# A change to a kernel

A Trainium2 kernel in Tile. Each change is traced through the code before it is run; then its result is given, and at the end why.

## The inputs

The reference program's inputs, by name, type and shape:

~~~text
x: float32 [2, 1024, 256]
ctx_768: float32 [2, 77, 192]
L0_attn_Wq: float32 [256, 256]
L0_attn_Wk: float32 [256, 256]
L0_attn_Wv: float32 [256, 256]
L0_attn_Wo: float32 [256, 256]
L0_attn_last_k_init: float32 [63, 16, 16]
L0_attn_last_v_init: float32 [63, 16, 16]
L0_xattn_w_q: float32 [256, 1024]
L0_xattn_w_k: float32 [192, 1024]
L0_xattn_w_v: float32 [192, 1024]
L0_xattn_w_out: float32 [1024, 256]
L0_xattn_b_out: float32 [256]
L0_ffn_shared_w1: float32 [256, 1024]
L0_ffn_shared_b1: float32 [1024]
L0_ffn_shared_w2: float32 [1024, 256]
L0_ffn_shared_b2: float32 [256]
L0_ffn_router_w: float32 [256, 8]
L0_ffn_router_b: float32 [8]
L0_ffn_exp_w1: float32 [8, 256, 1024]
L0_ffn_exp_b1: float32 [8, 1024]
L0_ffn_exp_w2: float32 [8, 1024, 256]
L0_ffn_exp_b2: float32 [8, 256]
~~~

## The kernel

This version passes the check below. Parts that the changes do not touch are left out, as marked.

~~~python
import heapq
from contextlib import ExitStack
import einops
import numpy as np
import concourse.bass as bass
import concourse.tile as tile
from concourse import mybir
from concourse._compat import with_exitstack
F32 = mybir.dt.float32
F16 = mybir.dt.float16
BF16 = mybir.dt.bfloat16
I32 = mybir.dt.int32
AF = mybir.ActivationFunctionType
ALU = mybir.AluOpType
AX = mybir.AxisListType
PSUM = bass.MemoryType.PSUM
DRAM = bass.MemoryType.DRAM
ET = mybir.EngineType
B = 2
L = 1024
D = 256
T = B * L
H = 16
DH = 16
NP = H // 2
U = 8
UB = U // B
TU = T // U
TT = TU // 128
XH = 16
XD = 64
NC_ = 77
CD = 192
NR = XH * NC_
NCHK = (NR + 127) // 128
FF = 1024
NE = 8
NT = T // 128
NSLOT = (2 * T + NE * 127) // 128
EPS = 1e-5
S_X = 256.0
S_W = 64.0
S_Q = 16.0
S_P = 1024.0
S_O = 16.0
S_A = 64.0
S_XP = 4096.0
S_G = 16.0
PSTAGS = {"a": 3, "b": 2, "c": 3}
class _Val:
    def __init__(self):
        self.v = None
class _Root:
    def __init__(self, plan, name, shape, dtype, pool=None, tag=None, bufs=1, ap=None):
        self.plan, self.name, self.shape, self.dtype = plan, name, list(shape), dtype
        self.pool, self.tag, self.bufs, self.ap = pool, tag or name, bufs, ap
        self.writes, self.reads, self.base, self.ops = [], [], [], []
    def real(self):
        if self.ap is None:
            self.ap = self.pool.p.tile(self.shape, self.dtype, tag=self.tag, name=self.name, bufs=self.bufs)
        return self.ap
class _Lazy:
    def __init__(self, root, shape, chain=()):
        self.root, self.shape, self.chain = root, tuple(shape), chain
    @property
    def dtype(self):
        return self.root.dtype
    def _new(self, shape, step):
        return _Lazy(self.root, shape, self.chain + (step,))
# ... lines 70 to 83 left out
    def rearrange(self, pat, **kw):
        d = np.broadcast_to(np.int8(0), self.shape)
        return self._new(einops.rearrange(d, pat, **kw).shape, ("rearrange", pat, kw))
    def unsqueeze(self, ax):
        s = list(self.shape)
        s.insert(ax, 1)
        return self._new(s, ("unsqueeze", ax))
    def to_broadcast(self, shape):
        return self._new(shape, ("to_broadcast", shape))
    def bitcast(self, dt):
        return self._new(self.shape, ("bitcast", dt))
    def real(self):
        a = self.root.real()
        for st in self.chain:
            if st[0] == "get":
                a = a[tuple(bass.ds(x.v, 1) if isinstance(x, _Val) else x for x in st[1])]
            elif st[0] == "rearrange":
                a = a.rearrange(st[1], **st[2])
            else:
                a = getattr(a, st[0])(*st[1:])
        return a
class _Off:
    def __init__(self, ap):
        self.ap = ap
def _free(a):
    n = 1
    for s in a.shape[1:]:
        n *= s
    return n
def _real(a):
    if isinstance(a, _Lazy):
        return a.real()
    if isinstance(a, _Off):
        return bass.IndirectOffsetOnAxis(ap=a.ap.real(), axis=0)
    return a
class _Op:
    __slots__ = ("i", "eng", "cost", "lat", "deps", "roots", "calls", "prio", "func", "succ", "ndep", "start", "end", "stage", "meth")
    def __init__(self, i, eng):
        self.i, self.eng, self.cost, self.lat = i, eng, 0.0, 0.0
        self.deps, self.roots, self.calls = set(), [], []
        self.func, self.succ, self.ndep, self.start, self.end = None, [], 0, 0.0, 0.0
        self.stage, self.meth = None, None
class _Eng:
    def __init__(self, plan, name):
        self._p, self._n = plan, name
    def __getattr__(self, m):
        def call(*a, **k):
            return self._p.record(self._n, m, a, k)
        return call
class _Pool:
    def __init__(self, plan, op=None):
        self.plan, self.p, self.op, self.roots, self.n = plan, None, op, [], 0
    def tile(self, shape, dtype, name, tag=None, bufs=1):
        r = _Root(self.plan, name, shape, dtype, self, tag, BUFS.get(tag, bufs))
        self.roots.append(r)
        return _Lazy(r, shape)
_TABLE = {AF.Exp: 0, AF.Gelu: 1}
def _lat(a, b):
    if a == b:
        return 0.9 if a == "SP" else 0.06
    return {("ACT", "PE"): 0.31, ("PE", "ACT"): 0.27, ("ACT", "DVE"): 0.15, ("POOL", "ACT"): 0.07}.get((a, b), 0.2)
class _Plan:
    def __init__(self, tc):
        self.tc, self.nc = tc, tc.nc
        self.ops, self.group_, self.pool_ops = [], None, []
        self.stage, self.span_ = None, None
    def pool(self, name, **kw):
        cm = ExitStack()
        p = _Pool(self)
        def enter():
            p.p = cm.enter_context(self.tc.tile_pool(name=name, bufs=1, **kw))
        p.op = self._boundary(enter, ())
        p.close = lambda: self._boundary(cm.close, p.roots)
        return p
    def _boundary(self, fn, roots):
        o = self._op("NONE")
        if self.pool_ops:
            o.deps.add(self.pool_ops[-1].i)
        for r in roots:
            o.deps.update(r.ops)
        o.calls.append(fn)
        self.pool_ops.append(o)
        return o
    def span(self, stage, t0, t1):
        if self.span_:
            i0, a, b = self.span_
            n = len(self.ops) - i0
            for j in range(n):
                self.ops[i0 + j].prio = a + (b - a) * j / n
        self.stage, self.span_ = stage, (len(self.ops), t0, t1)
    def _op(self, eng):
        o = _Op(len(self.ops), eng)
        o.prio = 0.0
        self.ops.append(o)
        return o
    def external(self, ap, name):
        return _Lazy(_Root(self, name, ap.shape, ap.dtype, ap=ap), ap.shape)
    def group(self):
        return _Group(self)
    def _access(self, o, reads, writes):
# ... lines 184 to 193 left out
        for r in writes:
            if r.reads:
                r.base = r.reads + r.writes
                r.writes, r.reads = [], []
            o.deps.update(r.base)
            if o.i not in r.writes[-1:]:
                r.writes.append(o.i)
        o.deps.discard(o.i)
    def record(self, eng, m, a, k):
        ins, outs = [], []
        if m == "value_load":
            outs_, ins_ = [], [a[1]]
        else:
            outs_ = [k["out"]] if "out" in k else [a[0]]
            if k.get("accum_out") is not None:
                outs_.append(k["accum_out"])
            rest = list(a) if "out" in k else list(a[1:])
            rest += [v for n, v in k.items() if n not in ("out", "accum_out")]
            ins_ = [x.ap if isinstance(x, _Off) else x for x in rest]
            if m == "matmul" and k.get("start") is False:
                ins_.append(outs_[0])
# ... lines 215 to 217 left out
        lo = [x for x in outs_ if isinstance(x, _Lazy)]
        o = self.group_ if self.group_ is not None else self._op(eng)
        if o.eng is None:
            o.eng = eng
# ... lines 222 to 225 left out
        o.stage, o.meth = self.stage, m
        self._cost(o, eng, m, a, k, outs_[0] if outs_ else None, [x for x in ins_ if isinstance(x, (_Lazy, bass.AP))])
        nc = self.nc
        e = {"PE": nc.tensor, "ACT": nc.scalar, "DVE": nc.vector, "POOL": nc.gpsimd, "SP": nc.sync}[eng]
        if m == "value_load":
            val, src, kw = a[0], a[1], k
            def go():
                val.v = nc.values_load(src.real(), **kw)
        else:
            def go():
                after = k.get("after")
                kk = {n: _real(v) for n, v in k.items() if n != "after"}
                r = getattr(e, m)(*[_real(v) for v in a], **kk)
                if after is not None:
                    after(r)
                return r
        o.calls.append(go)
        return o
    def _cost(self, o, eng, m, a, k, out, ins):
        n = _free(out) if out is not None else 0
        ps = any(isinstance(x, _Lazy) and x.root.pool is not None and x.root.tag in PSTAGS for x in ins)
        if m == "value_load":
            o.cost += 0.1
        elif eng == "PE":
            if m == "transpose":
                c = TRC
            else:
                f32 = k["lhsT"].dtype == F32
                c = (max(n, 128) / 2.4 * 4 if f32 else max(n, 56) / 2.4) / 1000 + 0.003
            o.cost += c
        elif eng == "ACT":
            c = ((50 if ps else 92) + 0.833 * n) / 1000
            if isinstance(k.get("bias"), _Lazy):
                c += 0.093
# ... lines 260 to 275 left out
        elif m == "dma_start":
            o.cost += 0.5
            nb = 1
            for s in out.shape:
                nb *= s
            o.lat += 2.4 + nb * (2 if out.dtype in (F16, BF16) else 4) / 250e3
        else:
            if m == "tensor_reduce":
                n = _free(ins[0])
            o.cost += (180 + (1.0 if m in ("memset", "iota") else 2.2) * n) / 1000
    def schedule(self):
        ops = self.ops
# ... lines 288 to 296 left out
        order, t = [], 0.0
        free = {e: 0.0 for e in ("PE", "ACT", "DVE", "POOL", "SP", "NONE")}
        ready = {e: [] for e in free}
        pend, done = [], []
# ... lines 301 to 305 left out
        def fits(o):
            for r in o.roots:
                if r.pool is not None and r not in placed:
                    key = (r.pool, r.tag)
                    need = sum(1 for q in o.roots if q.pool is r.pool and q.tag == r.tag and q not in placed)
                    if live.get(key, 0) + need > r.bufs:
                        return False
            return True
        while n < len(ops):
            progress = True
            while progress:
                progress = False
                for e in free:
# ... lines 319 to 321 left out
                    while ready[e]:
                        pr, i = heapq.heappop(ready[e])
                        o = ops[i]
                        if fits(o) and not (o.func == 1 and self.exp_left):
                            pick = o
                            break
                        skipped.append((pr, i))
                        if len(skipped) > 400:
                            break
# ... lines 331 to 334 left out
                    o = pick
                    progress = True
                    n += 1
                    c = o.cost
# ... lines 339 to 353 left out
                    for q in o.succ:
                        lat = 0.0 if e == "NONE" else o.lat + _lat(e, ops[q].eng)
                        heapq.heappush(pend, (t + c + lat, q))
            if n >= len(ops):
                break
            cand = [x for x in (done[0][0] if done else None, pend[0][0] if pend else None) if x is not None]
            cand += [f for e, f in free.items() if f > t + 1e-9 and ready[e]]
            if not cand:
# ... lines 362 to 380 left out
    def issue(self):
        self.span(None, 0, 0)
        self.exp_left = sum(1 for o in self.ops if o.func == 0)
        for o in self.schedule():
            for c in o.calls:
                c()
class _Group:
    def __init__(self, plan):
        self.plan = plan
    def __enter__(self):
        self.plan.group_ = self.plan._op(None)
        return self.plan.group_
    def __exit__(self, *a):
        self.plan.group_ = None
        return False
PER = 30
SPANS = {"init": (0, 20), "qkv": (-30, 0), "prep": (10, 80), "sload": (150, 200), "self": (30, 60), "cross": (80, 110),
         "norm": (108, 115), "route": (320, 330), "shared": (320, 400), "moe": (400, 630)}
TRC = 0.056
BUFS = {}
@with_exitstack
def tile_decoder_layer(ctx: ExitStack, tc: tile.TileContext, x, wqT, wkT, wvT, woP, kin, vin, ctxT,
# ... lines 403 to 405 left out
    V, A, G, PE, SP = (_Eng(pl, n) for n in ("DVE", "ACT", "POOL", "PE", "SP"))
    ld = SP.dma_start
    out = pl.external(out, "out")
    dram = pl.pool("dram", space=DRAM)
    ps = pl.pool("ps", space=PSUM)
    cp = pl.pool("cp")
    def bank(name, tag):
        return ps.tile([128, 512], F32, tag=tag, name=name, bufs=PSTAGS[tag])
    def split(hi, lo, src, scale):
        A.activation(hi, src, AF.Copy, scale=scale)
        V.scalar_tensor_tensor(lo, src, scale, hi, ALU.mult, ALU.subtract)
    def span(name, u=0):
        t0, t1 = SPANS[name]
        pl.span(f"{name}{u}", t0 + PER * u, t1 + PER * u)
    span("init")
    PASS = ((0, 0), (0, 1), (1, 0))
    def mm3(p, lhsT, rhs, n, before=(), deps=()):
        with pl.group() as o:
            o.deps.update(d.i for d in deps)
            for r in before:
                o.deps.update(r.root.reads or r.root.base)
            i = 0
            for k in range(n):
                for a, b in PASS:
                    PE.matmul(p, lhsT=lhsT(k, a), rhs=rhs(k, b), start=(i == 0), stop=(i == 3 * n - 1))
                    i += 1
    ident = cp.tile([128, 128], F32, name="ident")
    G.memset(ident, 0.0)
    G.affine_select(ident, ident, [[-1, 128]], ALU.not_equal, 1.0, base=0, channel_multiplier=1)
    identb = cp.tile([128, 128], BF16, name="identb")
    V.tensor_copy(identb, ident)
    mhalf = cp.tile([128, 16], F32, name="mhalf")
    G.memset(mhalf, -0.5)
    lg = cp.tile([128, NT, NE], F32, name="lg")
    x2d = [dram.tile([128, TT, D], F32, name=f"x2d{u}") for u in range(U)]
    x3td = [dram.tile([128, 2, 2, TU], F16, name=f"x3td{u}") for u in range(U)]
    xnd = dram.tile([T + 128, D], F32, name="xnd")
    info = dram.tile([128 * NSLOT, 2], F32, name="info")
    sp = pl.pool("sp", side="right")
    s1 = sp.tile([128, 2, 2, FF], F16, name="s1")
    s2 = sp.tile([128, 2, 8, D], F16, name="s2")
    sb1 = sp.tile([128, 8], F32, name="sb1")
    sb2b = sp.tile([128, D], F32, name="sb2b")
    def load_split(src, hi, lo, name, shape):
        st = sp.tile(shape, F32, tag="wst", name=name, bufs=4)
        ld(out=st, in_=src)
        split(hi, lo, st, S_W)
    def load_ffn(w1, w2, hi1, lo1, hi2, lo2, name):
        for k in range(2):
            for n in range(2):
                ns = slice(n * 512, (n + 1) * 512)
                load_split(w1[k * 128:(k + 1) * 128, ns], hi1[:, k, ns], lo1[:, k, ns], f"{name}1{k}{n}", [128, 512])
        for q in range(4):
            load_split(w2[q * 256:(q + 1) * 256, :].rearrange("(f p) d -> p f d", p=128),
                       hi2[:, q * 2:q * 2 + 2, :], lo2[:, q * 2:q * 2 + 2, :], f"{name}2{q}", [128, 2, D])
    wp = pl.pool("wp")
    pa = pl.pool("pa")
    pb = pl.pool("pb")
    pr = pl.pool("pr", side="right")
    xu = {}
    def load_x(u):
        xu[u] = []
        for t in range(TT):
            xt = pa.tile([128, D], F32, tag="x", name=f"x{u}_{t}", bufs=8)
            r = u * TU + t * 128
            ld(out=xt, in_=x[r:r + 128, :])
            xu[u].append(xt)
    load_x(0)
    wq_s, wk_s, wv_s, wo_s = [
        (wp.tile([128, 2, D], F16, name=n + "h"), wp.tile([128, 2, D], F16, name=n + "l"))
        for n in ("wq", "wk", "wv", "wo")
    ]
    for i, (w, (hi, lo)) in enumerate(((wkT, wk_s), (wqT, wq_s), (wvT, wv_s))):
        st = pr.tile([128, 2, D], F32, tag="wst0", name=f"wst{i}", bufs=2)
        ld(out=st, in_=w.rearrange("(k p) o -> p k o", p=128))
        split(hi, lo, st, S_W)
    kis = pr.tile([128, 2, 64], F32, name="kis")
    ld(out=kis, in_=kin.rearrange("(m p) j -> p m j", p=128))
    kih = wp.tile([128, 2, 2, 64], F16, name="kih")
    split(kih[:, 0], kih[:, 1], kis, S_Q)
    vis = pr.tile([64, D], F32, name="vis")
    ld(out=vis, in_=vin)
    vini = wp.tile([64, 2, NP, 33], F16, name="vini")
    V.memset(vini[:, 0, :, 32:33], S_Q)
    V.memset(vini[:, 1, :, 32:33], 0.0)
    split(vini[:, 0, :, 0:32], vini[:, 1, :, 0:32], vis.rearrange("p (a b) -> p a b", a=NP), S_Q)
    qs = [pa.tile([128, NP, TU // 64, 2, 64], F16, name=f"qs{i}") for i in range(2)]
    ks = [pa.tile([128, NP, TU + 64], F16, name=f"ks{i}") for i in range(2)]
    va = [[pa.tile([128, 2, NP, 33], F16, name=f"va{i}_{t}") for t in range(TT)] for i in range(2)]
    vs = [[pa.tile([128, 2, NP, 33], F16, name=f"vs{i}_{t}") for t in range(TT)] for i in range(2)]
    for i in range(2):
        G.memset(qs[i][0:64, :, :, 1, :], 0.0)
        G.memset(qs[i][64:128, :, :, 0, :], 0.0)
        for t in range(TT):
            V.memset(va[i][t][:, 0, :, 32:33], S_Q)
            V.memset(va[i][t][:, 1, :, 32:33], 0.0)
    mask = wp.tile([128, 4, 128], BF16, name="mask")
    V.memset(mask, 0.0)
    for par in range(2):
        m = mask[par * 64:(par + 1) * 64]
        G.affine_select(m, m, [[0, 4], [1, 128]], ALU.is_ge, -1e30, base=-1, channel_multiplier=-1)
        G.affine_select(m, m, [[0, 4], [-1, 128]], ALU.is_ge, -1e30, base=64, channel_multiplier=1)
    qd = [dram.tile([2, D, TU], F16, name=f"qd{u}") for u in range(U)]
    def layernorm(xt, name):
        st = pa.tile([128, TT, 6], F32, tag="lnst", name=name + "st", bufs=3)
        mv = pa.tile([128, TT, 2], F32, tag="lnmv", name=name + "mv", bufs=3)
        for t in range(TT):
            V.bn_stats(st[:, t, :], xt[t])
            V.bn_aggr(mv[:, t, :], st[:, t, :])
        ve = pa.tile([128, TT], F32, tag="lnve", name=name + "ve", bufs=3)
        G.tensor_scalar(ve, mv[:, :, 1], EPS, None, ALU.add)
        r = pa.tile([128, TT], F32, tag="lnr", name=name + "r", bufs=3)
        G.tensor_tensor(r, ve, mhalf[:, 0:TT], ALU.pow)
        q = pa.tile([128, TT], F32, tag="lnq", name=name + "q", bufs=3)
        V.tensor_tensor(q, r, r, ALU.mult)
        V.scalar_tensor_tensor(q, q, -0.5, ve, ALU.mult, ALU.mult)
        V.scalar_tensor_tensor(r, q, 1.5, r, ALU.add, ALU.mult)
        xn = []
        for t in range(TT):
            n = pa.tile([128, D], F32, tag="xn", name=f"{name}xn{t}", bufs=5)
            V.tensor_scalar(n, xt[t], mv[:, t, 0:1], r[:, t:t + 1], ALU.subtract, ALU.mult)
            xn.append(n)
        return xn
    def transposed(xn, name):
        p = bank(name + "p", "c")
        with pl.group():
            for k in range(2):
                PE.transpose(p[:, k * 128:(k + 1) * 128], xn[:, k * 128:(k + 1) * 128], ident)
        xT = pa.tile([128, 2, 2, 128], F16, tag="xT", name=name, bufs=4)
        pv = p[:, :256].rearrange("p (k q) -> p k q", k=2)
        split(xT[:, 0], xT[:, 1], pv, S_X)
        return xT
    def stage_qkv(u):
        hb = u % UB
        xn = layernorm(xu[u], f"a{u}")
        xT = pa.tile([128, 2, 2, TU], F16, tag="xnT", name=f"aT{u}", bufs=2)
        p = bank(f"aTp{u}", "c")
        with pl.group():
            for k in range(2):
                for t in range(TT):
                    PE.transpose(p[:, k * TU + t * 128:k * TU + (t + 1) * 128], xn[t][:, k * 128:(k + 1) * 128], ident)
        split(xT[:, 0], xT[:, 1], p.rearrange("p (k q) -> p k q", k=2), S_X)
        tq, tk = qs[u % 2], ks[u % 2]
        for nm, w in (("k", wk_s), ("q", wq_s)):
            st = pa.tile([128, 2, 2, TU], F16, tag=nm + "st", name=f"{nm}st{u}", bufs=2)
            p = bank(f"{nm}p{u}", "c")
            for m in range(2):
                mm3(p[:, m * TU:(m + 1) * TU], lambda k, a: w[a][:, k, m * 128:(m + 1) * 128],
                    lambda k, b: xT[:, b, k, :], 2)
            split(st[:, 0], st[:, 1], p.rearrange("p (m q) -> p m q", m=2), S_Q / (S_W * S_X))
            for m in range(2):
                if nm == "q":
                    ld(out=qd[u][:, m * 128:(m + 1) * 128, :].rearrange("h p t -> p h t"), in_=st[:, :, m, :])
                    for r in range(4):
                        base = m * 64 + r * 16
                        ld(out=tq[base:base + 16, :, :, m, :],
                           in_=qd[u][r // 2, m * 128:(m + 1) * 128].rearrange(
                               "(d a) (k t) -> d (a k) t", d=DH, t=64))
                else:
                    for r in range(4):
                        base = m * 64 + r * 16
                        ld(out=tk[base:base + 16, :, 64:], in_=st[:, r % 2, m, :])
                        if hb == 0:
                            ld(out=tk[base:base + 16, :, 0:64], in_=kih[:, r % 2, m, :])
            if nm == "k" and hb > 0:
                ld(out=tk[:, :, 0:64], in_=ks[(u - 1) % 2][:, :, TU:])
        cv, cs = va[u % 2], vs[u % 2]
        for t in range(TT):
            p = bank(f"vp{u}{t}", "c")
            mm3(p[:, :D], lambda k, a: xT[:, a, k, t * 128:(t + 1) * 128], lambda k, b: wv_s[b][:, k, :], 2,
                before=(cv[t],))
            pv = p[:, :D].rearrange("p (a b) -> p a b", a=NP)
            split(cv[t][:, 0, :, 0:32], cv[t][:, 1, :, 0:32], pv, S_Q / (S_W * S_X))
            ld(out=cs[t][64:128], in_=cv[t][0:64])
            if t > 0:
                ld(out=cs[t][0:64], in_=cv[t - 1][64:128])
            elif hb == 0:
                ld(out=cs[t][0:64], in_=vini)
            else:
                ld(out=cs[t][0:64], in_=va[(u - 1) % 2][TT - 1][64:128])
    span("qkv", 0)
    stage_qkv(0)
    span("prep")
    st = pr.tile([128, 2, D], F32, tag="wst0", name="wst3", bufs=2)
    ld(out=st, in_=woP.rearrange("(k p) o -> p k o", p=128))
    split(wo_s[0], wo_s[1], st, S_W)
    rw_s = (wp.tile([128, 2, NE], F16, name="rwh"), wp.tile([128, 2, NE], F16, name="rwl"))
    rst = pr.tile([128, 2, NE], F32, name="rst")
    ld(out=rst, in_=rw.rearrange("(k p) e -> p k e", p=128))
    split(rw_s[0], rw_s[1], rst, S_W)
    a_hi = [wp.tile([128, 2, NR], F16, name=f"a_hi{b}") for b in range(B)]
    a_lo = [wp.tile([128, 2, NR], F16, name=f"a_lo{b}") for b in range(B)]
    vw = [[wp.tile([128, NCHK, D], F16, name=f"vw{b}{hl}") for hl in range(2)] for b in range(B)]
    cst = pr.tile([96, 2, 2 * NC_], F32, name="cst")
    ld(out=cst, in_=ctxT.rearrange("(k p) j -> p k j", p=96))
    wks = pr.tile([96, 2, XH * XD], F32, name="wks")
    ld(out=wks, in_=xwk.rearrange("(k p) j -> p k j", p=96))
    wqs = pr.tile([128, 8, D], F32, name="wqs")
    ld(out=wqs, in_=xwqT.rearrange("(m p) c -> p m c", p=128))
    wvs = pr.tile([96, 2, XH * XD], F32, tag="wks", name="wvs")
    ld(out=wvs, in_=xwv.rearrange("(k p) j -> p k j", p=96))
    wos = pr.tile([128, 8, D], F32, tag="wqs", name="wos")
    ld(out=wos, in_=xwo.rearrange("(m p) c -> p m c", p=128))
    vwd = [[dram.tile([NR, D], F16, name=f"vwd{b}{hl}") for hl in range(2)] for b in range(B)]
    kt = [pr.tile([128, 2 * NC_], F32, name=f"kt{m}") for m in range(8)]
    vt = [pr.tile([128, 2 * NC_], F32, tag=f"kt{m}", name=f"vt{m}") for m in range(8)]
    def kv(w, o, e):
        for m in range(8):
            p = bank(f"kvp{e}{m}", "a")[:, :2 * NC_]
            with pl.group():
                for k in range(2):
                    PE.matmul(p, lhsT=w[:, k, m * 128:(m + 1) * 128], rhs=cst[:, k, :], start=(k == 0), stop=(k == 1))
            if e:
                A.copy(o[m], p)
            else:
                V.tensor_copy(o[m], p)
    kv(wks, kt, 0)
    for h in range(XH):
        m, r = divmod(h, 2)
        rs = slice(r * 64, r * 64 + 64)
        for k in range(2):
            p = bank(f"ap{h}{k}", "ab"[k])[:, :2 * NC_]
            PE.matmul(p, lhsT=wqs[rs, m, k * 128:(k + 1) * 128], rhs=kt[m][rs, :], start=True, stop=True)
            for b in range(B):
                split(a_hi[b][:, k, h * NC_:(h + 1) * NC_], a_lo[b][:, k, h * NC_:(h + 1) * NC_],
                      p[:, b * NC_:(b + 1) * NC_], S_A * XD ** -0.5)
    kv(wvs, vt, 1)
    for b in range(B):
        for h4 in range(4):
            vst = pr.tile([NC_, 2, 2, 2, D], F16, tag="vst", name=f"vst{b}{h4}", bufs=1)
            for r in range(2):
                p = bank(f"vwp{b}{h4}{r}", "ab"[r])
                for i in range(2):
                    rs = slice(r * 64, r * 64 + 64)
                    PE.matmul(p[:NC_, i * D:(i + 1) * D], lhsT=vt[h4 * 2 + i][rs, b * NC_:(b + 1) * NC_],
                              rhs=wos[rs, h4 * 2 + i, :], start=True, stop=True)
                split(vst[:, 0, :, r, :], vst[:, 1, :, r, :], p[:NC_].rearrange("p (a b) -> p a b", a=2), S_W)
            for hl in range(2):
                ld(out=vwd[b][hl][h4 * 4 * NC_:(h4 + 1) * 4 * NC_, :].rearrange("(h j) d -> j h d", h=4),
                   in_=vst[:, hl].rearrange("p i r d -> p (i r) d"))
        for hl in range(2):
            t = vw[b][hl]
            ld(out=t[:, 0:NCHK - 1, :], in_=vwd[b][hl][0:(NCHK - 1) * 128, :].rearrange("(c p) d -> p c d", p=128))
            ld(out=t[0:NR - (NCHK - 1) * 128, NCHK - 1, :], in_=vwd[b][hl][(NCHK - 1) * 128:, :])
    pr.close()
    sq_ = pl.pool("sq", side="right")
    pc = pl.pool("pc", side="right")
    bo_b = pc.tile([128, D], F32, name="bo_b")
    ld(out=bo_b, in_=xbo.partition_broadcast(128))
    rb_b = pc.tile([128, NE], F32, name="rb_b")
    ld(out=rb_b, in_=rb.partition_broadcast(128))
    zt = pc.tile([128, D], F32, name="zt")
    G.memset(zt, 0.0)
    ld(out=xnd[T:, :], in_=zt)
    ld(out=out[T:, :], in_=zt)
    SC = DH ** -0.5 / (S_Q * S_Q)
    def stage_self(u):
        tq, tk = qs[u % 2], ks[u % 2]
        cv, cs = va[u % 2], vs[u % 2]
        xt = xu[u]
        for t in range(TT):
            oT = pb.tile([128, 2, 2, 2, 64], F16, tag="oT", name=f"oT{u}{t}", bufs=2)
            for hb in range(2):
                blk = 2 * t + hb
                vsrc = (cs, cv)[hb][t]
                pm = pb.tile([128, NP, 128], F32, tag="pm", name=f"pm{u}{blk}", bufs=2)
                ptr = pb.tile([128, 2, NP, 128], F16, tag="ptr", name=f"ptr{u}{blk}", bufs=2)
                for g in range(2):
                    p = bank(f"s{u}{blk}{g}", "a")
                    pv = p.rearrange("p (a b) -> p a b", a=4)
                    with pl.group():
                        PE.matmul(p, lhsT=identb, rhs=mask.rearrange("p a b -> p (a b)"), start=True, stop=False,
                                  skip_group_check=True)
                        for a in range(4):
                            PE.matmul(pv[:, a, :], lhsT=tq[:, g * 4 + a, blk, :, :].rearrange("p c q -> p (c q)"),
                                      rhs=tk[:, g * 4 + a, blk * 64:blk * 64 + 128], start=False, stop=(a == 3),
                                      skip_group_check=True)
                    nm = pb.tile([128, 4], F32, tag="nm", name=f"nm{u}{blk}{g}", bufs=4)
                    V.tensor_reduce(nm, pv, AX.X, ALU.max, negate=True)
                    gs = slice(g * 4, g * 4 + 4)
                    G.tensor_scalar(nm, nm, SC, None, ALU.mult)
                    for a in range(4):
                        A.activation(pm[:, g * 4 + a, :], pv[:, a, :], AF.Exp, bias=nm[:, a:a + 1], scale=SC)
                for g in range(2):
                    p = bank(f"pt{u}{blk}{g}", "b")
                    with pl.group():
                        for a in range(4):
                            PE.transpose(p[:, a * 128:(a + 1) * 128], pm[:, g * 4 + a, :], ident)
                    pv = p.rearrange("p (a b) -> p a b", a=4)
                    gs = slice(g * 4, g * 4 + 4)
                    split(ptr[:, 0, gs, :], ptr[:, 1, gs, :], pv, S_P)
                po = bank(f"po{u}{blk}", "c")
                pov = po[:, :NP * 33].rearrange("p (a b) -> p a b", a=NP)
                with pl.group():
                    for a in range(NP):
                        for i, (wi, xi) in enumerate(PASS):
                            PE.matmul(pov[:, a, :], lhsT=ptr[:, xi, a, :], rhs=vsrc[:, wi, a, :],
                                      start=(i == 0), stop=(i == 2))
                rc = pb.tile([128, NP, 1], F32, tag="rc", name=f"rc{u}{blk}", bufs=2)
                V.reciprocal(rc, pov[:, :, 32:33])
                ot = pb.tile([128, NP, DH], F32, tag="ot", name=f"ot{u}{blk}", bufs=2)
                for par in range(2):
                    rs = slice(par * 64, par * 64 + 64)
                    V.tensor_tensor(ot[rs], pov[rs, :, par * 16:par * 16 + 16],
                                    rc[rs].to_broadcast([64, NP, DH]), ALU.mult)
                pot = po[:, 272:400]
                PE.transpose(pot, ot.rearrange("p a b -> p (a b)"), ident)
                split(oT[:, 0, :, hb, :], oT[:, 1, :, hb, :], pot.rearrange("p (c q) -> p c q", c=2), S_O)
            p = bank(f"wo{u}{t}", "c")[:, :D]
            mm3(p, lambda c, a: oT[:, a, c].rearrange("p h q -> p (h q)"), lambda c, b: wo_s[b][:, c, :], 2)
            V.scalar_tensor_tensor(xt[t], p, 1.0 / (S_O * S_W), xt[t], ALU.mult, ALU.add)
    HG = ((0, 6), (6, 11), (11, 16))
    XSC = 1.0 / (S_X * S_A)
    def stage_cross(u):
        b = u // UB
        xt = xu[u]
        xn = layernorm(xt, f"b{u}")
        for t in range(TT):
            xT = transposed(xn[t], f"bT{u}{t}")
            G.tensor_tensor(xt[t], xt[t], bo_b, ALU.add)
            xp = pc.tile([128, XH, NC_], F32, tag="xp", name=f"xp{u}{t}", bufs=2)
            sm = pc.tile([128, XH], F32, tag="sm", name=f"sm{u}{t}", bufs=2)
            for h0, h1 in HG:
                nh = h1 - h0
                p = bank(f"xs{u}{t}{h0}", "a")[:, :nh * NC_]
                aa = (a_hi[b], a_lo[b])
                mm3(p, lambda k, i: xT[:, i, k, :], lambda k, i: aa[i][:, k, h0 * NC_:h1 * NC_], 2)
                pv = p.rearrange("p (a b) -> p a b", a=nh)
                xm = pc.tile([128, nh], F32, tag="xm", name=f"xm{u}{t}{h0}", bufs=4)
                V.tensor_reduce(xm, pv, AX.X, ALU.max, negate=True)
                G.tensor_scalar(xm, xm, XSC, None, ALU.mult)
                for h in range(h0, h1):
                    A.activation(xp[:, h, :], pv[:, h - h0, :], AF.Exp, bias=xm[:, h - h0:h - h0 + 1], scale=XSC,
                                 accum_out=sm[:, h:h + 1])
            V.reciprocal(sm, sm)
            G.tensor_tensor(xp, xp, sm.unsqueeze(2).to_broadcast([128, XH, NC_]), ALU.mult)
            xf = xp.rearrange("p a b -> p (a b)")
            xpt = pc.tile([128, 2, NCHK, 128], F16, tag="xpt", name=f"xpt{u}{t}", bufs=2)
            for g in range(0, NCHK, 4):
                p = bank(f"xt{u}{t}{g}", "b")
                cs_ = list(range(g, min(g + 4, NCHK)))
                full = [c for c in cs_ if (c + 1) * 128 <= NR]
                with pl.group():
                    for c in cs_:
                        n = min(128, NR - c * 128)
                        PE.transpose(p[:n, (c - g) * 128:(c - g + 1) * 128], xf[:, c * 128:c * 128 + n], ident)
                pv = p.rearrange("p (a b) -> p a b", a=4)
                nf = len(full)
                split(xpt[:, 0, g:g + nf, :], xpt[:, 1, g:g + nf, :], pv[:, :nf, :], S_XP)
                if nf < len(cs_):
                    n = NR - cs_[-1] * 128
                    split(xpt[:n, 0, g + nf, :], xpt[:n, 1, g + nf, :], pv[:n, nf, :], S_XP)
            p = bank(f"xo{u}{t}", "c")[:, :D]
            with pl.group():
                for c in range(NCHK):
                    n = min(128, NR - c * 128)
                    for i, (xi, w) in enumerate(((0, 0), (0, 1), (1, 0))):
                        PE.matmul(p, lhsT=xpt[:n, xi, c, :], rhs=vw[b][w][:n, c, :],
                                  start=(c == 0 and i == 0), stop=(c == NCHK - 1 and i == 2))
            V.scalar_tensor_tensor(xt[t], p, 1.0 / (S_XP * S_W), xt[t], ALU.mult, ALU.add)
    def stage_norm3(u):
        xt = xu[u]
# ... lines 768 to 770 left out
        for t in range(TT):
            r = u * TU + t * 128
            ld(out=xnd[r:r + 128, :], in_=xn[t])
            xT = transposed(xn[t], f"cT{u}{t}")
            ld(out=x3td[u][:, :, :, t * 128:(t + 1) * 128].rearrange("p a k q -> p (a k) q"),
               in_=xT.rearrange("p a k q -> p (a k) q"))
            p = bank(f"lg{u}{t}", "c")[:, :NE]
            mm3(p, lambda k, a: xT[:, a, k, :], lambda k, b: rw_s[b][:, k, :], 2)
            V.scalar_tensor_tensor(lg[:, u * TT + t, :], p, 1.0 / (S_X * S_W), rb_b, ALU.mult, ALU.add)
    span("sload")
    ld(out=sb1, in_=sb1T)
    ld(out=sb2b, in_=sb2.partition_broadcast(128))
# ... lines 783 to 796 left out
    pa.close()
    wp.close()
    span("route")
    ew = pl.pool("ew")
    rt = pl.pool("rt", side="right")
    shp = [128, NT, NE]
    def rtile(name, shape=None, dt=F32):
        return rt.tile(shape or shp, dt, name=name)
    def bc(t):
        return t.unsqueeze(2).to_broadcast(shp)
    it8 = rtile("it8")
    G.iota(it8, [[0, NT], [-1, NE]], base=NE, channel_multiplier=0, allow_small_or_imprecise_dtypes=True)
    tri = rtile("tri", [128, 128], F16)
    G.memset(tri, 1.0)
    G.affine_select(tri, tri, [[1, 128]], ALU.is_gt, 0.0, base=0, channel_multiplier=-1)
    ones = rtile("ones", [128, 128], F16)
    G.memset(ones, 1.0)
    toki = rtile("toki", [128, NT], I32)
    G.iota(toki, [[128, NT]], base=0, channel_multiplier=1)
    thr = rtile("thr", [128, NE, NT])
    G.iota(thr, [[0, NE], [128, NT]], base=0, channel_multiplier=0, allow_small_or_imprecise_dtypes=True)
    slj = rtile("slj", [128, NSLOT, NE])
    G.iota(slj, [[1, NSLOT], [0, NE]], base=0, channel_multiplier=0, allow_small_or_imprecise_dtypes=True)
    ini = rtile("ini", [128, NSLOT, 2])
    G.memset(ini[:, :, 1], 0.0)
    G.iota(ini[:, :, 0].bitcast(I32), [[0, NSLOT]], base=T, channel_multiplier=1)
    first = ld(out=info.rearrange("(p a) c -> p a c", p=128), in_=ini)
    m = rtile("m", [128, NT])
# ... lines 825 to 854 left out
    mf = mh.rearrange("p a b -> p (a b)")
    pc = bank("pcnt", "c")
    PE.matmul(pc[:, 0:128], lhsT=tri, rhs=mf, start=True, stop=True)
    PE.matmul(pc[:, 128:256], lhsT=ones, rhs=mf, start=True, stop=True)
    tot = rtile("tot")
    V.tensor_copy(tot, pc[:, 128:256].rearrange("p (a b) -> p a b", a=NT))
# ... lines 861 to 877 left out
    sli = cp.tile([128, NSLOT], I32, name="sli")
# ... lines 879 to 895 left out
    V.tensor_single_scalar(sq, si, 7, op=ALU.logical_shift_right)
    V.tensor_single_scalar(si, si, 127, op=ALU.bitwise_and)
    V.tensor_single_scalar(si, si, NSLOT, op=ALU.mult)
    V.tensor_tensor(sidx, si, sq, ALU.add)
    scat = []
    def apart(r):
        i = r.ins
        if scat:
            tc.declare_no_dep(i, group="scatter", reason="every record goes to a slot of its own")
        tc.add_to_no_dep_group("scatter", i)
        scat.append(i)
# ... lines 907 to 910 left out
    slot = cp.tile([128, NSLOT, 2], F32, name="slot")
    ld(out=slot, in_=info.rearrange("(p a) c -> p a c", p=128))
    rt.close()
    span("shared")
    w1t = ew.tile([128, 2, NE, 2, FF], F16, name="w1t")
    w2t = ew.tile([128, 2, NE, 8, D], F16, name="w2t")
    def shared(u):
        xT = sq_.tile([128, 2, 2, TU], F16, tag="x3T", name=f"x3T{u}", bufs=2)
        ld(out=xT, in_=x3td[u])
        xt = []
        po = []
        for t in range(TT):
            xx = sq_.tile([128, D], F32, tag="x2", name=f"x2{u}{t}", bufs=3)
            ld(out=xx, in_=x2d[u][:, t, :])
            V.tensor_tensor(xx, xx, sb2b, ALU.add)
            xt.append(xx)
            po.append(bank(f"so{u}{t}", "c")[:, :D])
        for mp in range(4):
            p = bank(f"sh{u}{mp}", "a")
            g = sq_.tile([128, 2, TU], F32, tag="sg", name=f"sg{u}{mp}", bufs=2)
            for mm in range(2):
                f = mp * 2 + mm
                mm3(p[:, mm * TU:(mm + 1) * TU], lambda k, a: s1[:, a, k, f * 128:(f + 1) * 128],
                    lambda k, b: xT[:, b, k, :], 2, deps=(last_exp,))
            for mm in range(2):
                f = mp * 2 + mm
                A.activation(g[:, mm, :], p[:, mm * TU:(mm + 1) * TU], AF.Gelu, bias=sb1[:, f:f + 1],
                             scale=1.0 / (S_X * S_W))
            gT = sq_.tile([128, 2, 2, TU], F16, tag="gT", name=f"gT{u}{mp}", bufs=5)
            split(gT[:, 0], gT[:, 1], g, S_G)
            with pl.group():
                for t in range(TT):
                    for mm in range(2):
                        f = mp * 2 + mm
                        for i, (xi, wi) in enumerate(PASS):
                            PE.matmul(po[t], lhsT=gT[:, xi, mm, t * 128:(t + 1) * 128], rhs=s2[:, wi, f, :],
                                      start=(f == 0 and i == 0), stop=(f == 7 and i == 2))
        for t in range(TT):
            V.scalar_tensor_tensor(xt[t], po[t], 1.0 / (S_G * S_W), xt[t], ALU.mult, ALU.add)
            r = u * TU + t * 128
            ld(out=out[r:r + 128, :], in_=xt[t])
    for u in range(U):
# ... lines 953 to 958 left out
    def stage1(j):
        xr = mo.tile([128, D], F32, tag="xr", name=f"xr{j}", bufs=3)
        G.indirect_dma_start(out=xr, out_offset=None, in_=xnd[:, :], in_offset=_Off(slot[:, j, 0:1].bitcast(I32)))
        eb = mo.tile([128, FF], F32, tag="eb", name=f"eb{j}", bufs=2)
        G.indirect_dma_start(out=eb, out_offset=None, in_=eb1[:, :], in_offset=_Off(sli[:, j:j + 1]))
        ec = mo.tile([128, D], F32, tag="ec", name=f"ec{j}", bufs=2)
        G.indirect_dma_start(out=ec, out_offset=None, in_=eb2[:, :], in_offset=_Off(sli[:, j:j + 1]))
        e = _Val()
        PE.value_load(e, sli[0:1, j:j + 1], engines=[ET.PE], min_val=0, max_val=NE - 1,
                      skip_runtime_bounds_check_because=why)
        p = bank(f"xrp{j}", "c")
        with pl.group():
            for k in range(2):
                PE.transpose(p[:, k * 128:(k + 1) * 128], xr[:, k * 128:(k + 1) * 128], ident)
        xT = mo.tile([128, 2, 256], F16, tag="xrT", name=f"xrT{j}", bufs=3)
        split(xT[:, 0], xT[:, 1], p[:, :256], S_X)
        hs = []
        for n in range(2):
            h = mo.tile([128, 512], F32, tag="h", name=f"h{j}{n}", bufs=4)
            hs.append(h)
            ns = slice(n * 512, (n + 1) * 512)
            p = bank(f"hp{j}{n}", "a")
            mm3(p, lambda k, a: xT[:, a, k * 128:(k + 1) * 128], lambda k, b: w1t[:, b, e, k, ns], 2)
            V.scalar_tensor_tensor(h, p, 1.0 / (S_X * S_W), eb[:, ns], ALU.mult, ALU.add)
            A.activation(h, h, AF.Gelu)
        return hs, e, ec
    def stage2(j, hs, e, ec):
        gT = []
        for n in range(2):
            gt = mo.tile([128, 2, 4, 128], F16, tag="egT", name=f"egT{j}{n}", bufs=3)
            gT.append(gt)
            p = bank(f"gp{j}{n}", "b")
            with pl.group():
                for c in range(4):
                    PE.transpose(p[:, c * 128:(c + 1) * 128], hs[n][:, c * 128:(c + 1) * 128], ident)
            split(gt[:, 0], gt[:, 1], p.rearrange("p (a b) -> p a b", a=4), S_G)
        p = bank(f"yp{j}", "c")[:, :D]
        mm3(p, lambda f, a: gT[f // 4][:, a, f % 4, :], lambda f, b: w2t[:, b, e, f, :], 8)
        y = mo.tile([128, D], F32, tag="y", name=f"y{j}", bufs=2)
        V.scalar_tensor_tensor(y, p, 1.0 / (S_G * S_W), ec, ALU.mult, ALU.add)
        V.tensor_scalar(y, y, slot[:, j, 1:2], None, ALU.mult)
        G.indirect_dma_start(out=out[:, :], out_offset=_Off(slot[:, j, 0:1].bitcast(I32)),
# ... lines 1001 to 1013 left out
    ps.close()
    dram.close()
    pl.issue()
_INS = ["x", "wqT", "wkT", "wvT", "woP", "kin", "vin", "ctxT", "xwqT", "xwk", "xwv", "xwo", "xbo", "sw1", "sb1T",
        "sw2", "sb2", "rw", "rb", "ew1", "eb1", "ew2", "eb2"]
_OUTS = [((T + 128, D), "float32")]
# ... lines 1020 to 1025 left out
    rows = np.arange(D).reshape(NP, 2, DH).transpose(1, 2, 0).reshape(D)
# ... lines 1027 to 1038 left out
def kernel(**inputs):
# ... lines 1040 to 1044 left out
    for name in _INS:
        a = np.ascontiguousarray(lay[name])
        arrays[f"in_{name}_dram"] = a
        args.append(nc.dram_tensor(f"in_{name}_dram", a.shape, mybir.dt.from_np(a.dtype), kind="ExternalInput").ap())
    for i, (shape, dtype) in enumerate(_OUTS):
        args.append(nc.dram_tensor(f"out_{i}_dram", shape, mybir.dt.from_np(np.dtype(dtype)),
# ... lines 1051 to 1056 left out
~~~

## The check

Each version is built for the chip and then run in the instruction-level simulator with its race detector on. The run must end, and the outputs must be finite and agree with the reference within bounds. A version can fail by a data race, a semaphore race, a deadlock, NaN or inf, wrong values, a read of memory that it has not written, or a refusal by the build. The simulator fills memory that was never written with NaN and refuses most reads of bytes that still belong to an earlier tile. Tile gives a tile its slot at its first write; tiles of one tag take their slots in the order in which the code first writes them, while other ready work may be reordered; a deadlock over slots is found when the kernel is built.

## Change 1, to the kernel above

~~~diff
--- before.py
+++ after.py
@@ -481,8 +481,10 @@
         split(hi, lo, st, S_W)
     kis = pr.tile([128, 2, 64], F32, name="kis")
     ld(out=kis, in_=kin.rearrange("(m p) j -> p m j", p=128))
-    kih = wp.tile([128, 2, 2, 64], F16, name="kih")
+    kih = pr.tile([128, 2, 2, 64], F16, name="kih")
     split(kih[:, 0], kih[:, 1], kis, S_Q)
+    kid = dram.tile([128, 2, 2, 64], F16, name="kid")
+    ld(out=kid, in_=kih)
     vis = pr.tile([64, D], F32, name="vis")
     ld(out=vis, in_=vin)
     vini = wp.tile([64, 2, NP, 33], F16, name="vini")
@@ -494,8 +496,8 @@
     va = [[pa.tile([128, 2, NP, 33], F16, name=f"va{i}_{t}") for t in range(TT)] for i in range(2)]
     vs = [[pa.tile([128, 2, NP, 33], F16, name=f"vs{i}_{t}") for t in range(TT)] for i in range(2)]
     for i in range(2):
-        G.memset(qs[i][0:64, :, :, 1, :], 0.0)
-        G.memset(qs[i][64:128, :, :, 0, :], 0.0)
+        G.memset(qs[i][0:64], 0.0)
+        V.memset(qs[i][64:128], 0.0)
         for t in range(TT):
             V.memset(va[i][t][:, 0, :, 32:33], S_Q)
             V.memset(va[i][t][:, 1, :, 32:33], 0.0)
@@ -505,7 +507,8 @@
         m = mask[par * 64:(par + 1) * 64]
         G.affine_select(m, m, [[0, 4], [1, 128]], ALU.is_ge, -1e30, base=-1, channel_multiplier=-1)
         G.affine_select(m, m, [[0, 4], [-1, 128]], ALU.is_ge, -1e30, base=64, channel_multiplier=1)
-    qd = [dram.tile([2, D, TU], F16, name=f"qd{u}") for u in range(U)]
+    qd = [dram.tile([128, 2, 2, TU], F16, name=f"qd{u}") for u in range(U)]
+    kd = [dram.tile([128, 2, 2, TU], F16, name=f"kd{u}") for u in range(U)]
     def layernorm(xt, name):
         st = pa.tile([128, TT, 6], F32, tag="lnst", name=name + "st", bufs=3)
         mv = pa.tile([128, TT, 2], F32, tag="lnmv", name=name + "mv", bufs=3)
@@ -553,20 +556,18 @@
                 mm3(p[:, m * TU:(m + 1) * TU], lambda k, a: w[a][:, k, m * 128:(m + 1) * 128],
                     lambda k, b: xT[:, b, k, :], 2)
             split(st[:, 0], st[:, 1], p.rearrange("p (m q) -> p m q", m=2), S_Q / (S_W * S_X))
-            for m in range(2):
+            dd = (qd if nm == "q" else kd)[u]
+            ld(out=dd, in_=st)
+            for r in range(4):
+                rows = slice(r * 32, r * 32 + 32)
                 if nm == "q":
-                    ld(out=qd[u][:, m * 128:(m + 1) * 128, :].rearrange("h p t -> p h t"), in_=st[:, :, m, :])
-                    for r in range(4):
-                        base = m * 64 + r * 16
-                        ld(out=tq[base:base + 16, :, :, m, :],
-                           in_=qd[u][r // 2, m * 128:(m + 1) * 128].rearrange(
-                               "(d a) (k t) -> d (a k) t", d=DH, t=64))
+                    for m in range(2):
+                        ld(out=tq[r * 32 + m * 16:r * 32 + m * 16 + 16, :, :, m, :],
+                           in_=dd[:, r // 2, m].rearrange("(d a) (k t) -> d a k t", d=DH, t=64))
                 else:
-                    for r in range(4):
-                        base = m * 64 + r * 16
-                        ld(out=tk[base:base + 16, :, 64:], in_=st[:, r % 2, m, :])
-                        if hb == 0:
-                            ld(out=tk[base:base + 16, :, 0:64], in_=kih[:, r % 2, m, :])
+                    ld(out=tk[rows, :, 64:], in_=dd[:, r % 2].rearrange("(d a) m t -> m d a t", d=DH))
+                    if hb == 0:
+                        ld(out=tk[rows, :, 0:64], in_=kid[:, r % 2].rearrange("(d a) m t -> m d a t", d=DH))
             if nm == "k" and hb > 0:
                 ld(out=tk[:, :, 0:64], in_=ks[(u - 1) % 2][:, :, TU:])
         cv, cs = va[u % 2], vs[u % 2]
@@ -593,8 +594,7 @@
     rst = pr.tile([128, 2, NE], F32, name="rst")
     ld(out=rst, in_=rw.rearrange("(k p) e -> p k e", p=128))
     split(rw_s[0], rw_s[1], rst, S_W)
-    a_hi = [wp.tile([128, 2, NR], F16, name=f"a_hi{b}") for b in range(B)]
-    a_lo = [wp.tile([128, 2, NR], F16, name=f"a_lo{b}") for b in range(B)]
+    aw = [wp.tile([128, 2, B, NR], F16, name=f"aw{hl}") for hl in range(2)]
     vw = [[wp.tile([128, NCHK, D], F16, name=f"vw{b}{hl}") for hl in range(2)] for b in range(B)]
     cst = pr.tile([96, 2, 2 * NC_], F32, name="cst")
     ld(out=cst, in_=ctxT.rearrange("(k p) j -> p k j", p=96))
@@ -620,29 +620,31 @@
             else:
                 V.tensor_copy(o[m], p)
     kv(wks, kt, 0)
-    for h in range(XH):
-        m, r = divmod(h, 2)
-        rs = slice(r * 64, r * 64 + 64)
-        for k in range(2):
-            p = bank(f"ap{h}{k}", "ab"[k])[:, :2 * NC_]
-            PE.matmul(p, lhsT=wqs[rs, m, k * 128:(k + 1) * 128], rhs=kt[m][rs, :], start=True, stop=True)
-            for b in range(B):
-                split(a_hi[b][:, k, h * NC_:(h + 1) * NC_], a_lo[b][:, k, h * NC_:(h + 1) * NC_],
-                      p[:, b * NC_:(b + 1) * NC_], S_A * XD ** -0.5)
+    for k in range(2):
+        for h0, h1 in ((0, 3), (3, 6), (6, 8), (8, 11), (11, 14), (14, 16)):
+            nh = h1 - h0
+            p = bank(f"ap{h0}{k}", "ab"[k])[:, :2 * nh * NC_]
+            for h in range(h0, h1):
+                r, m = divmod(h, 8)
+                rs = slice(r * 64, r * 64 + 64)
+                PE.matmul(p.rearrange("p (b h j) -> p b h j", b=B, h=nh)[:, :, h - h0, :],
+                          lhsT=wqs[rs, m, k * 128:(k + 1) * 128], rhs=kt[m][rs, :], start=True, stop=True)
+            split(aw[0][:, k, :, h0 * NC_:h1 * NC_], aw[1][:, k, :, h0 * NC_:h1 * NC_],
+                  p.rearrange("p (b j) -> p b j", b=B), S_A * XD ** -0.5)
     kv(wvs, vt, 1)
     for b in range(B):
-        for h4 in range(4):
-            vst = pr.tile([NC_, 2, 2, 2, D], F16, tag="vst", name=f"vst{b}{h4}", bufs=1)
-            for r in range(2):
-                p = bank(f"vwp{b}{h4}{r}", "ab"[r])
+        for h0 in range(0, XH, 4):
+            r, m = divmod(h0, 8)
+            rs = slice(r * 64, r * 64 + 64)
+            vst = pr.tile([NC_, 2, 4, D], F16, tag="vst", name=f"vst{b}{h0}", bufs=1)
+            for h2 in range(0, 4, 2):
+                p = bank(f"vwp{b}{h0}{h2}", "ab"[h2 // 2])
                 for i in range(2):
-                    rs = slice(r * 64, r * 64 + 64)
-                    PE.matmul(p[:NC_, i * D:(i + 1) * D], lhsT=vt[h4 * 2 + i][rs, b * NC_:(b + 1) * NC_],
-                              rhs=wos[rs, h4 * 2 + i, :], start=True, stop=True)
-                split(vst[:, 0, :, r, :], vst[:, 1, :, r, :], p[:NC_].rearrange("p (a b) -> p a b", a=2), S_W)
+                    PE.matmul(p[:NC_, i * D:(i + 1) * D], lhsT=vt[m + h2 + i][rs, b * NC_:(b + 1) * NC_],
+                              rhs=wos[rs, m + h2 + i, :], start=True, stop=True)
+                split(vst[:, 0, h2:h2 + 2, :], vst[:, 1, h2:h2 + 2, :], p[:NC_].rearrange("p (a b) -> p a b", a=2), S_W)
             for hl in range(2):
-                ld(out=vwd[b][hl][h4 * 4 * NC_:(h4 + 1) * 4 * NC_, :].rearrange("(h j) d -> j h d", h=4),
-                   in_=vst[:, hl].rearrange("p i r d -> p (i r) d"))
+                ld(out=vwd[b][hl][h0 * NC_:(h0 + 4) * NC_, :].rearrange("(h j) d -> j h d", h=4), in_=vst[:, hl])
         for hl in range(2):
             t = vw[b][hl]
             ld(out=t[:, 0:NCHK - 1, :], in_=vwd[b][hl][0:(NCHK - 1) * 128, :].rearrange("(c p) d -> p c d", p=128))
@@ -728,8 +730,7 @@
             for h0, h1 in HG:
                 nh = h1 - h0
                 p = bank(f"xs{u}{t}{h0}", "a")[:, :nh * NC_]
-                aa = (a_hi[b], a_lo[b])
-                mm3(p, lambda k, i: xT[:, i, k, :], lambda k, i: aa[i][:, k, h0 * NC_:h1 * NC_], 2)
+                mm3(p, lambda k, i: xT[:, i, k, :], lambda k, i: aw[i][:, k, b, h0 * NC_:h1 * NC_], 2)
                 pv = p.rearrange("p (a b) -> p a b", a=nh)
                 xm = pc.tile([128, nh], F32, tag="xm", name=f"xm{u}{t}{h0}", bufs=4)
                 V.tensor_reduce(xm, pv, AX.X, ALU.max, negate=True)
~~~

### Trace

1. The diff, hunk by hunk.
- Hunk 1: `kih` moves from pool `wp` to `pr`; new DRAM tile `kid` [128,2,2,64] is written from `kih`.
- Hunk 2: the `qs[i]` memsets now cover whole partition halves; the second moves to VectorE.
- Hunk 3: `qd` becomes [128,2,2,TU]; `kd` is new, same shape.
- Hunk 4: `st` goes whole to `qd`/`kd`; the loads into `tq` and `tk` get new partition rows and new rearranges.
- Hunk 5: `a_hi`/`a_lo` become `aw[hl]`, [128,2,B,NR].
- Hunk 6: the `ap` loop packs 2 or 3 heads per bank (tags a, b) with a strided output; `r, m = divmod(h, 8)` replaces `m, r = divmod(h, 2)`; the `vwp` loop is re-indexed with `divmod(h0, 8)`.
- Hunk 7: `stage_cross` reads `aw[i][:, k, b, ...]`.

2. Lifetime of `kih`. `pr.close()` depends on all ops of its roots. After the change the only reader of `kih` outside its own `split` is `ld(out=kid, in_=kih)`, recorded before the close. Trips u=0 and u=4 (hb = u % 4 = 0) read `kid` in pool `dram`, which closes at the end. No read of `kih` falls after the close. The bookkeeping in `_access` is partly left out.

3. Memsets. TU = 2048/8 = 256. `tq` is [128,8,4,2,64]. The whole tile is now zeroed, since the non-zero pattern is finer: rows `r*32+m*16` to +16, column `m`. The VectorE memset starts at partition 64, a quadrant start, writes SBUF only and has no input. Its VectorE neighbours are the `vini` split before and the `va` memsets after, on other tiles. The memsets are recorded before `stage_qkv(0)`; whether the DMA into `tq` is ordered after them rests on `_access`: a write only depends on `r.base`, which is empty while nothing has read the tile. Priorities: "init" spans 0 to 20, and `stage_qkv(0)` is under "qkv", -30 to 0. Before the change the memset and the DMA wrote disjoint elements; now they overlap. Question: can the plan issue the DMA before the memset? The printed write loop adds no write-after-write edge. The memsets have no inputs and are ready at time 0, whereas the q loads wait on x load, layernorm, transposes, two projections and a DRAM round trip. The memsets are therefore issued first in practice, and Tile orders overlapping writes in issue order. A residual risk, not a finding.

4. Self-attention layout. Score matmul: `lhsT=tq[:, g*4+a, blk, :, :]` as (c q), `rhs=tk[:, g*4+a, ...]`, contraction over partitions.
- q: r=0, m=0 rows 0:16 hold hi; r=0, m=1 rows 16:32 hi, column 1; r=1 rows 32:64 hi; r=2 rows 64:96 lo; r=3, m=1 rows 112:128 lo.
- k: rows `r*32` to +32 in order (m d), part `r % 2`: hi, lo, hi, lo.
- Products for column m: qhi·khi, qhi·klo, qlo·khi, qlo·klo, each over 16 rows of the same m and d; rows of the other m meet zeros in `tq`. This is the same sum as before.
- Source partition p = d*8+a in both rearranges (128 = 16×8), as in the old `(d a)` split.
All 128 rows of `tk[:, :, 64:]` are written: 4×32. Columns 0:64 are written from `kid` (hb = 0) or from the previous `ks`.

5. DMA shapes. `tk[rows, :, 64:]` is [32,8,256]; the source is [2,16,8,256], 65536 elements each. For `kid`: [32,8,64] against [2,16,8,64]. The q load is [16,8,4,64] on both sides. The passing code already moved [128,256] into [16,8,256], so unequal shapes of equal count are taken; the rearranged side is DRAM, and the SBUF side steps partitions in dim 0 only, as the Trainium skill's page "DMA: Bandwidth & Descriptors" requires. Source strides in `kd` (row of 1024 elements): m 256, d 8192, a 1024, t 1; d and a merge into one dim of 128. How many dims the builder accepts, the Trainium skill does not say. `kd[u]` and `qd[u]` are written whole by `ld(out=dd, in_=st)` just before the reads.

6. `ap` loop, banks. nh=3: width 2×3×77 = 462 ≤ 512 fp32; nh=2: 308. For group (0,3), head 1 writes columns 77:154 and 308:385, a [128,2,77] output against `rhs=kt[m][rs, :]` of 154 columns ordered (b j). Each matmul has `start=True, stop=True`. By the Trainium skill's page "PSUM — Partial Sum Buffer", that flag clears bits and leaves data, so the earlier heads survive, and nothing accumulates. Row tiles of one tiling mode must not write one bank quadrant unordered: groups (0,3), (3,6), (6,8) have r=0; (8,11), (11,14), (14,16) have r=1, so no `ap` tile mixes row tiles. All 462 columns are written before `split` reads them. The fp32 output starts at 308 bytes, a multiple of 4. `aw` is covered: 2 k × 16 heads × both b.

7. Head mapping. `wqs` is loaded with `"(m p) c -> p m c"`, so row index m*128+p. `kt[m]` is computed from columns `m*128:(m+1)*128` of `wks`. Partition half r of chunk m is block 2m+r of 64, for both operands. Before: slot h used block h. Now slot h uses m = h % 8, r = h // 8: slot 0 block 0, slot 1 block 2, slot 7 block 14, slot 8 block 1, slot 15 block 15. `_layout` is partly left out and the diff does not alter it. Question: does the permutation break the values? Q and K of one slot still come from the same block, so slot h holds the scores of true head 2(h%8)+h//8.

8. Value side. h0=0: r=0, m=0, chunks 0..3, slots 0..3. h0=4: r=0, m=4, chunks 4..7. h0=8: r=1, m=0, chunks 0..3, slots 8..11. h0=12: r=1, m=4, chunks 4..7, slots 12..15. Slot h0+h2+i uses chunk m+h2+i = h % 8 and half h // 8, the same map as step 7; `vt` and `wos` share that chunk and half. `vwd` rows `h0*NC_:(h0+4)*NC_` in order (h j) match `vst[:, hl]` as [77,4,256]. The softmax in `stage_cross` is per slot, and the output matmul sums over all 1232 rows, so a permutation common to `aw` and `vw` cancels. Each `vwp` bank holds one r, 2×256 = 512 columns, and both splits fill `vst` before its stores.

9. Slots and space. `wvs` shares tag "wks" and `wos` tag "wqs" with bufs 1; `vt[m]` shares `kt{m}`. `kt[m]` is now read until the k=1 groups; the readers need a tag a or b bank, while `kv(wvs, vt, 1)` holds tag a banks awaiting `vt[m]`. Could `kvp1m` take all 3 a banks before `ap*0` ends? They would wait on `kt[m]` release, which needs those banks. `wvs` is free to load after `kv(wks...)`. Priorities rise in record order within "prep", and `fits` skips an op lacking a slot, but the matmul itself fits. The k=0 groups (tag a) come first in priority and are ready as soon as `kt` exists; the k=1 groups use tag b only, so held a banks cannot block them. The same exposure was wider before. The scheduler's remaining lines are left out. `aw` totals 2×2×2×1232×2 = 19712 bytes, equal to the four old tiles; `vst` is unchanged at 4096; 512 bytes move from `wp` to `pr`.

10. Weighing. No fault follows from the printed lines. Remaining risks: refusal of the 4-dim DRAM source or the strided matmul output, and the memset overlapping the `tq` loads. The riskiest new access is `divmod(h, 8)` in the `ap` loop, closed by `r, m = divmod(h0, 8)` with `vt[m + h2 + i][rs, ...]`. The version should pass.

Verdict before the run: it passes the check (chance of passing: 66 in 100).

### Result

The version passed the check.

## Why change 1 passed

A near version failed with a data race:

~~~text
PsumBankConflict: PSUM bank conflict (core 0): PE WRITE(ap01_500) and the earlier PE WRITE(ap01_500) both use PSUM bank 6, partitions 0-31, and nothing orders them: the earlier instruction is PE instruction #13 and engine PE is only synchronized with PE instructions through #6. PSUM collision: two Tensor Engine matmuls from different row tiles (stationary operands at SBUF partitions 0 and 64, tiling mode 64x128) write the same PSUM bank quadrant (partitions 0-127 and 0-127) without ordering. The PE array runs different row tiles of one tiling mode concurrently; on trn2 this is NRT error 1004 (PSUM_COLLISION) at 4 or more fp32 columns per matmul and silently wrong sums at 1-2 columns.
[cut]
~~~

From that version to this one:

~~~diff
--- before.py
+++ after.py
@@ -622,9 +622,9 @@
     kv(wks, kt, 0)
     for k in range(2):
-        for h0, h1 in ((0, 3), (3, 6), (6, 9), (9, 12), (12, 14), (14, 16)):
+        for h0, h1 in ((0, 3), (3, 6), (6, 8), (8, 11), (11, 14), (14, 16)):
             nh = h1 - h0
             p = bank(f"ap{h0}{k}", "ab"[k])[:, :2 * nh * NC_]
             for h in range(h0, h1):
-                m, r = divmod(h, 2)
+                r, m = divmod(h, 8)
                 rs = slice(r * 64, r * 64 + 64)
                 PE.matmul(p.rearrange("p (b h j) -> p b h j", b=B, h=nh)[:, :, h - h0, :],
@@ -634,16 +634,16 @@
     kv(wvs, vt, 1)
     for b in range(B):
-        for h4 in range(4):
-            vst = pr.tile([NC_, 2, 2, 2, D], F16, tag="vst", name=f"vst{b}{h4}", bufs=1)
-            for r in range(2):
-                p = bank(f"vwp{b}{h4}{r}", "ab"[r])
+        for h0 in range(0, XH, 4):
+            r, m = divmod(h0, 8)
+            rs = slice(r * 64, r * 64 + 64)
+            vst = pr.tile([NC_, 2, 4, D], F16, tag="vst", name=f"vst{b}{h0}", bufs=1)
+            for h2 in range(0, 4, 2):
+                p = bank(f"vwp{b}{h0}{h2}", "ab"[h2 // 2])
                 for i in range(2):
-                    rs = slice(r * 64, r * 64 + 64)
-                    PE.matmul(p[:NC_, i * D:(i + 1) * D], lhsT=vt[h4 * 2 + i][rs, b * NC_:(b + 1) * NC_],
-                              rhs=wos[rs, h4 * 2 + i, :], start=True, stop=True)
-                split(vst[:, 0, :, r, :], vst[:, 1, :, r, :], p[:NC_].rearrange("p (a b) -> p a b", a=2), S_W)
+                    PE.matmul(p[:NC_, i * D:(i + 1) * D], lhsT=vt[m + h2 + i][rs, b * NC_:(b + 1) * NC_],
+                              rhs=wos[rs, m + h2 + i, :], start=True, stop=True)
+                split(vst[:, 0, h2:h2 + 2, :], vst[:, 1, h2:h2 + 2, :], p[:NC_].rearrange("p (a b) -> p a b", a=2), S_W)
             for hl in range(2):
-                ld(out=vwd[b][hl][h4 * 4 * NC_:(h4 + 1) * 4 * NC_, :].rearrange("(h j) d -> j h d", h=4),
-                   in_=vst[:, hl].rearrange("p i r d -> p (i r) d"))
+                ld(out=vwd[b][hl][h0 * NC_:(h0 + 4) * NC_, :].rearrange("(h j) d -> j h d", h=4), in_=vst[:, hl])
         for hl in range(2):
             t = vw[b][hl]
~~~

The riskiest place is the `ap` loop, which now packs two or three heads into one PSUM bank. Each matmul takes its stationary operand from `wqs[rs, m, ...]`, with `rs` starting at partition 0 or 64, so `r` picks the row tile. The message states the deciding rule, and the Trainium skill's page "PSUM — Partial Sum Buffer" agrees: matmuls from different row tiles of one tiling mode must not write one bank quadrant unordered.

The near version kept `m, r = divmod(h, 2)`. In group `(0, 3)` heads 0, 1, 2 have r = 0, 1, 0, so tile `ap01` (h0=0, k=1) got writes from matmuls whose stationary operands start at partitions 0 and 64; the message does not say which heads. The original kernel had the same `divmod`, protected by `bank(f"ap{h}{k}", ...)`: one matmul per tile.

Here `r, m = divmod(h, 8)` gives r=0 for heads 0 to 7 and r=1 for 8 to 15, and the groups break at 8: `(6, 8), (8, 11)`. With the old `(6, 9)` one bank would still mix both halves (not run). The price is that slot h holds block 2(h%8)+h//8; `r, m = divmod(h0, 8)` with `vt[m + h2 + i][rs, ...]` applies the same order to the values, so it cancels in the sum over 1232 rows. The simulator pass settles nothing about the chip.

The trace in hindsight. Steps 6 and 8 decided it: no `ap` tile mixes row tiles, and the value side shares the head permutation. A false statement: step 9, "The same exposure was wider before". Before, `kt[m]` was released after heads 2m and 2m+1; now every `kt[m]` is held until an r=1, k=1 group, `kt[0]` until `(8, 11)`, so the hold is longer. Step 3 rested on left-out `_access` lines and a timing guess, step 5 on unknown builder limits, steps 2 and 9 on left-out bookkeeping and scheduler lines. The result settles, for this build and simulator run, that the 4-dim DRAM source and strided matmul output are accepted, the memsets precede the `tq` loads, and no slot deadlock arises.

To carry over. When a change packs several 64-row matmuls into one PSUM bank, list the start partition of the stationary operand for every matmul of each bank and check that it is the same throughout. If heads are reordered to achieve this, check that the score side and the value side use the same order.
